# A change to a kernel

A Trainium2 kernel in raw Bass. Each change is traced through the code before it is run; then its result is given, and at the end why.

## The inputs

From the reference program:

~~~python
kernel_name = 'mk_adj_preln_d4_adj_r2_7bc2c4'
~~~

The reference program's inputs, by name, type and shape:

~~~text
x: float32 [64, 128, 256]
adj: float32 [128, 128]
L0_gnn_W: float32 [256, 256]
L0_gnn_a: float32 [512, 1]
L0_gnn_beta: float32 [1]
L1_gnn_weight: float32 [256, 256]
L1_gnn_bias: float32 [256]
L2_gnn_w3_w: float32 [256, 512]
L2_gnn_w3_b: float32 [256]
L2_gnn_u3_w: float32 [256, 256]
L2_gnn_u3_b: float32 [256]
L2_gnn_w4_w: float32 [256, 512]
L2_gnn_w4_b: float32 [256]
L2_gnn_w5_w: float32 [256, 512]
L2_gnn_w5_b: float32 [256]
L2_gnn_u5_w: float32 [256, 256]
L2_gnn_u5_b: float32 [256]
L3_gnn_Wq: float32 [256, 256]
L3_gnn_bq: float32 [256]
L3_gnn_Wk: float32 [256, 256]
L3_gnn_bk: float32 [256]
L3_gnn_Wv: float32 [256, 256]
L3_gnn_bv: float32 [256]
L3_gnn_Wo: float32 [256, 256]
L3_gnn_bo: float32 [256]
~~~

## The kernel

This version passes the check below. Parts that the changes do not touch are left out, as marked.

~~~python
import numpy as np
import concourse.bass as bass
from concourse import mybir
from contextlib import ExitStack
F32 = mybir.dt.float32
F32R = mybir.dt.float32r
ACT = mybir.ActivationFunctionType
ALU = mybir.AluOpType
AX = mybir.AxisListType
B, N, D = 64, 128, 256
GB = 4
G = B // GB
C = D // 128
TOK = GB * N
H, HD = 8, 32
HR = 128 // HD
EPS = 1e-5
AHEAD = 4
# ... lines 19 to 23 left out
def need(eng, sem, value):
    if not isinstance(value, int) or value > 0:
        eng.wait_ge(sem, value)
def settle(eng, settled):
    eng.sem_inc(settled, 1)
# ... lines 29 to 36 left out
def exists(g, end=G):
    return not isinstance(g, int) or g < end
def bcast(ap, n):
    return ap.unsqueeze(2).to_broadcast([ap.shape[0], ap.shape[1], n])
def bcast_mid(ap, n):
    return ap.unsqueeze(1).to_broadcast([ap.shape[0], n, ap.shape[1]])
class Chip:
    pass
def rows_of(w):
    return w.rearrange("(c p) d -> p c d", p=128)
def column_of(v):
# ... lines 48 to 53 stand in the diff
        sem = lambda n: ctx.enter_context(nc.semaphore(n))
        a_bc = sb("a_bc", [128, 2, D])
        wa_prod = sb("wa_prod", [128, 2, C, D])
        not_adj = sb("not_adj", [128, N])
        bank = ctx.enter_context(nc.psum_tensor("prep_bank", [128, 512], F32))
        adj_landed, w_landed, cleared, ident_ready, transposed, evacuated, mask_half, prod_ready, wa_ready = map(sem, (
            'adj_landed', 'w_landed', 'cleared', 'ident_ready', 'transposed', 'evacuated', 'mask_half', 'prod_ready',
            'wa_ready'))
# ... lines 62 to 75 stand in the diff
            pool.memset(c.eps[:], EPS).then_inc(cleared, 1)
            pool.memset(c.power[:], -0.5).then_inc(cleared, 1)
            pool.memset(c.minus[:], -1.0).then_inc(cleared, 1)
            pool.wait_ge(cleared, 1)
            pool.affine_select(out=c.ident[:], in_=c.ident[:], compare_op=ALU.not_equal, fill=1.0,
                               base=0, pattern=[[-1, N]], channel_multiplier=1).then_inc(ident_ready, 1)
            pool.memset(c.v_aug[:], 1.0).then_inc(cleared, 1)
        @block.tensor
        def _(pe):
            pe.wait_ge(ident_ready, 1)
            pe.wait_ge(adj_landed, 16)
            pe.transpose(bank[:, 0:N], c.adj[:], c.ident[:]).then_inc(transposed, 1)
        @block.scalar
        def _(act):
            act.wait_ge(transposed, 1)
            act.activation(c.adjT[:], bank[:, 0:N], ACT.Copy).then_inc(evacuated, 1)
        @block.vector
        def _(dve):
            dve.wait_ge(adj_landed, 16)
            dve.tensor_scalar(not_adj[:], c.adj[:], -1.0, 1.0, ALU.mult, ALU.add).then_inc(mask_half, 1)
            dve.wait_ge(mask_half, 1)
            dve.tensor_scalar(c.mask[:], not_adj[:], -1e9, None, ALU.mult).then_inc(mask_half, 1)
            dve.wait_ge(w_landed, 3 * 16)
            for k in range(2):
                dve.tensor_tensor(wa_prod[:, k], c.W0[:], bcast_mid(a_bc[:, k, :], C), ALU.mult).then_inc(prod_ready, 1)
            dve.wait_ge(prod_ready, 2)
            dve.tensor_reduce(c.wa[:], wa_prod[:], AX.X, ALU.add).then_inc(wa_ready, 1)
class Norm:
    def __init__(self, nc, ctx, tag):
        sb = lambda n, s: ctx.enter_context(nc.sbuf_tensor(tag + n, s, F32))
        sem = lambda n: ctx.enter_context(nc.semaphore(tag + n))
        self.stats, self.mv = sb("stats", [128, GB, 6]), sb("mv", [128, GB, 2])
        self.ve, self.neg = sb("ve", [128, GB]), sb("neg", [128, GB])
        self.stats_ready, self.aggregated, self.taken = sem("stats_ready"), sem("aggregated"), sem("taken")
        self.rstd_ready, self.factors_ready = sem("rstd_ready"), sem("factors_ready")
# ... lines 111 to 121 left out
def norm_factors(pool, c, norm, g):
    at = bass.ds(g * GB, GB)
    pool.wait_ge(norm.aggregated, g * GB + GB)
    need(pool, norm.factors_ready, g)
    pool.tensor_tensor(norm.ve[:], norm.mv[:, :, 1], c.eps[:], ALU.add).then_inc(norm.taken, 1)
    pool.tensor_tensor(norm.neg[:], norm.mv[:, :, 0], c.minus[:], ALU.mult).then_inc(norm.taken, 1)
    pool.wait_ge(norm.taken, g * 2 + 2)
# ... lines 129 to 135 stand in the diff
        sem = lambda n: ctx.enter_context(nc.semaphore("l0_" + n))
        bank = lambda n: ctx.enter_context(nc.psum_tensor("l0_" + n, [128, 512], F32))
        xn = [sb(f"xn{p}", [128, GB, D]) for p in range(2)]
        hT = [sb(f"hT{p}", [128, C, TOK]) for p in range(2)]
        hw = [sb(f"hw{p}", [128, GB, D]) for p in range(2)]
        bhw = [sb(f"bhw{p}", [128, GB, D]) for p in range(2)]
        leak, e, prob = sb("leak", [128, GB, N]), sb("e", [128, GB, N]), sb("prob", [128, GB, N])
        probT = sb("probT", [128, TOK])
# ... lines 144 to 154 stand in the diff
            'normed', 'rows_ready', 'rows_taken', 't_ready', 'hT_ready', 's_ready', 'w_ready', 'hw_ready', 'bhw_ready', 'leak_ready', 'lrelu_ready', 'e_ready',
# ... lines 156 to 161 stand in the diff
                pe.wait_ge(normed, g * GB + GB)
                need(pe, hT_ready, g * C)
                for k in range(C):
                    for b in range(GB):
                        last = pe.transpose(pT[k][:, b * N:b * N + N], xn[p][:, b, k * 128:k * 128 + 128], c.ident[:])
                    last.then_inc(t_ready, 1)
            def token_rows(g, p):
                pe.wait_ge(hT_ready, g * C + C)
# ... lines 170 to 173 left out
            def scores(g):
# ... lines 175 to 178 left out
                last.then_inc(s_ready, 1)
# ... lines 180 to 187 left out
            def turn_probs(g):
                pe.wait_ge(prob_ready, g * GB + GB)
                need(pe, probT_ready, g)
                for b in range(GB):
                    last = pe.transpose(pP[:, b * N:b * N + N], prob[:, b, :], c.ident[:])
                last.then_inc(pt_ready, 1)
            def attend(g, p):
                pe.wait_ge(probT_ready, g + 1)
                pe.wait_ge(hw_ready, g * 2 + 2)
                need(pe, u_ready, g * GB)
                for b in range(GB):
                    last = pe.matmul(pO[b // 2][:, (b % 2) * D:(b % 2) * D + D], probT[:, b * N:b * N + N],
# ... lines 200 to 205 stand in the diff
                if exists(g + 2):
                    turn_tokens(g + 2, p)
                turn_probs(g)
# ... lines 209 to 214 stand in the diff
            scores(0)
# ... lines 216 to 221 stand in the diff
                act.wait_ge(norm_in.factors_ready, g + 1)
                need(act, t_ready, (g - 1) * C)
                for b in range(GB):
                    i = g * GB + b
                    act.activation(xn[p][:, b, :], c.x[:, bass.ds(i, 1), :].rearrange("p a d -> p (a d)"), ACT.Relu,
                                   bias=c.nmr[:, bass.ds(i, 1)], scale=c.rstd[:, bass.ds(i, 1)]).then_inc(normed, 1)
            def take_hT(g, p):
                for k in range(C):
                    act.wait_ge(t_ready, g * C + k + 1)
                    act.activation(hT[p][:, k, :], pT[k][:], ACT.Copy).then_inc(hT_ready, 1)
            def take_rows(g):
                act.wait_ge(rows_ready, g + 1)
                need(act, s_ready, g)
                for rows, one, other in ((rows_a, 0, 1), (rows_b, 1, 0)):
                    act.activation(rows[:], pS[0:2, :], ACT.Identity, scale=c.ident[0:2, one:one + 1],
                                   bias=c.ident[0:2, other:other + 1]).then_inc(rows_taken, 1)
            def take_scores(g):
                act.wait_ge(s_ready, g + 1)
                need(act, lrelu_ready, g)
                act.mul(leak[:].rearrange("p a b -> p (a b)"), pS[:], 0.2).then_inc(leak_ready, 1)
            def take_hw(g, p):
                need(act, o_ready, (g - 1) * 2)
                need(act, bhw_ready, g - 1)
                for k in range(2):
                    act.wait_ge(w_ready, g * 2 + k + 1)
                    act.activation(hw[p][:, 2 * k:2 * k + 2, :].rearrange("p a b -> p (a b)"), pW[k][:], ACT.Copy
                                   ).then_inc(hw_ready, 1)
            def take_probT(g):
                act.wait_ge(pt_ready, g + 1)
                need(act, o_ready, g * 2)
                act.activation(probT[:], pP[:], ACT.Copy).then_inc(probT_ready, 1)
# ... lines 253 to 257 left out
                    act.activation(prob[:, b, :], e[:, b, :], ACT.Exp, bias=top[:, b:b + 1],
                                   accum_out=total[:, b:b + 1]).then_inc(prob_ready, 1)
            def elu_exp(g):
# ... lines 261 to 266 stand in the diff
                if exists(g + 2):
                    take_hT(g + 2, p)
                if exists(g + 1):
                    take_scores(g + 1)
                if not isinstance(g, int) or g > 0:
                    elu_exp(g - 1)
                take_probT(g)
                if exists(g + 3):
# ... lines 275 to 281 stand in the diff
            take_rows(0)
            take_scores(0)
            take_hT(1, 1)
            norm(2, 0)
# ... lines 286 to 292 stand in the diff
                pool.wait_ge(hw_ready, g * 2 + 2)
                need(pool, u_ready, (g - 1) * GB)
# ... lines 295 to 307 stand in the diff
            for g in range(AHEAD):
# ... lines 309 to 314 stand in the diff
            flat = lambda ap: ap.rearrange("p a b -> p (a b)")
            def masked_scores(g):
                dve.wait_ge(leak_ready, g + 1)
                need(dve, prob_ready, g * GB)
                dve.tensor_tensor(flat(e[:]), pS[:], flat(leak[:]), ALU.max).then_inc(lrelu_ready, 1)
                dve.wait_ge(lrelu_ready, g + 1)
                dve.tensor_tensor(e[:], e[:], bcast_mid(c.adj[:], GB), ALU.mult).then_inc(e_ready, 1)
                dve.wait_ge(e_ready, g + 1)
                dve.tensor_reduce(top[:], e[:], AX.X, ALU.max, negate=True).then_inc(top_ready, 1)
            def invert_totals(g):
                dve.wait_ge(prob_ready, g * GB + GB)
                need(dve, u_ready, g * GB)
# ... lines 327 to 333 stand in the diff
                    dve.wait_ge(o_ready, g * 2 + b // 2 + 1)
# ... lines 335 to 340 stand in the diff
                dve.scalar_tensor_tensor(flat(ex[:]), flat(u[:]), 0.0, flat(ex[:]), ALU.max, ALU.add
                                         ).then_inc(elu_ready, 1)
                dve.wait_ge(elu_ready, g + 1)
                xg = flat(c.x[:, bass.ds(g * GB, GB), :])
                dve.scalar_tensor_tensor(xg, flat(ex[:]), -1.0, xg, ALU.add, ALU.add).then_inc(x_ready, 1)
            def body(g, p):
                if exists(g + 1):
                    masked_scores(g + 1)
                invert_totals(g)
# ... lines 350 to 355 stand in the diff
                    norm_statistics(dve, c, norm_in, g + AHEAD)
                if isinstance(g, int) and g == PEEL - 1:
                    for later in range(g + 1 + AHEAD, G):
                        dve.wait_ge(c.x_landed[later], 16)
# ... lines 360 to 365 stand in the diff
            masked_scores(0)
            over_groups(dve, body, peel=PEEL)
# ... lines 368 to 415 stand in the diff
                need(act, z_ready, (g - 1) * 2)
                for k in range(C):
                    act.wait_ge(y_ready, g * C + k + 1)
                    act.activation(yT[p][0][:, k, :], pY[p][k][:], ACT.Copy).then_inc(y_hi_ready, 1)
            def normed(g, p):
                need(act, y_ready, (g - 1) * C)
                for b in range(GB):
                    i = g * GB + b
                    act.activation(h[p][:, b, :], c.x[:, bass.ds(i, 1), :].rearrange("p a d -> p (a d)"), ACT.Relu,
                                   bias=c.nmr[:, bass.ds(i, 1)], scale=c.rstd[:, bass.ds(i, 1)]).then_inc(h_ready, 1)
            def body(g, p):
                if exists(g + 2):
# ... lines 428 to 473 stand in the diff
                pe.wait_ge(h_ready, g * GB + GB)
                need(pe, y_lo_ready, (g - 1) * C)
                for k in range(C):
                    for b in range(GB):
                        last = pe.matmul(pY[p][k][:, b * N:b * N + N], h[p][:, b, k * 128:k * 128 + 128], c.adjT[:],
                                         start=True, stop=True)
                    last.then_inc(y_ready, 1)
            def project(g, p):
                pe.wait_ge(y_hi_ready, g * C + C)
                pe.wait_ge(y_lo_ready, g * C + C)
                need(pe, x_ready, (g - 1) * 2)
                for b in range(GB):
# ... lines 486 to 492 stand in the diff
            def body(g, p):
                if exists(g + 1):
# ... lines 495 to 513 stand in the diff
                for k in range(C):
                    dve.wait_ge(y_hi_ready, g * C + k + 1)
                    dve.tensor_tensor(yT[p][1][:, k, :], pY[p][k][:], yT[p][0][:, k, :].bitcast(F32), ALU.subtract
                                      ).then_inc(y_lo_ready, 1)
            def body(g, p):
                if exists(g + 1):
                    take_y(g + 1, 1 - p)
                dve.wait_ge(biased, g + 1)
                for k in range(2):
                    dve.wait_ge(z_ready, g * 2 + k + 1)
                    xk = c.x[:, bass.ds(g * GB + 2 * k, 2), :].rearrange("p a b -> p (a b)")
                    dve.tensor_tensor(xk, pZ[p][k][:], xk, ALU.add).then_inc(x_ready, 1)
                dve.wait_ge(x_ready, g * 2 + 2)
# ... lines 527 to 536 stand in the diff
        sb = lambda n, s, d=F32: ctx.enter_context(nc.sbuf_tensor("l2_" + n, s, d))
        bank = lambda n: ctx.enter_context(nc.psum_tensor("l2_" + n, [128, 512], F32))
        nat = sb("nat", [128, GB, D])
        hT = [sb(f"hT{q}", [128, C, TOK]) for q in range(2)]
        hT_s = [[sb(f"hT_{n}{q}", [128, C, TOK], F32R) for n in ("hi", "lo")] for q in range(2)]
# ... lines 542 to 545 left out
        pR, pZ, pH, pT = ([bank(f"p{n}{k}") for k in range(C)] for n in "RZHT")
        (h0_ready, nat_ready, t_ready, hT0_ready, hT_hi_ready, hT_lo_ready, a_ready, a_hi_ready,
         a_lo_ready, r_ready, z_ready, hv_ready, r_sig, rsum_ready, zsum_ready, z_sig, hv_tanh, rh_ready, rh_hi_ready, rh_lo_ready, d_ready,
         zd_ready, new_h, f_ready, x_ready) = (
            ctx.enter_context(nc.semaphore("l2_" + n)) for n in (
# ... lines 551 to 553 left out
        block = ctx.enter_context(nc.Block())
        flat = lambda ap: ap.rearrange("p a b -> p (a b)")
# ... lines 556 to 578 left out
        def _(pe):
# ... lines 580 to 585 left out
            def back_to_nodes(q, ready):
                for half in range(2):
                    for b in (2 * half, 2 * half + 1):
                        for k in range(C):
                            at = (b % 2) * D + k * 128
# ... lines 591 to 656 left out
        def _(act):
# ... lines 658 to 720 left out
        def _(pool):
            with pool.Fori(0, G) as g:
                norm_factors(pool, c, norm, g)
        @block.vector
        def _(dve):
# ... lines 726 to 761 left out
            def turn(j, pos):
# ... lines 763 to 778 left out
                for co in range(C):
                    dve.wait_ge(rsum_ready, K * C + co + 1)
                    dve.wait_ge(z_ready, K * C + co + 1)
                    dve.tensor_tensor(z[:, co, :], pZ[co][:], rsum[:, co, :], ALU.add).then_inc(zsum_ready, 1)
                if nxt:
                    take_gathered(*nxt)
                if prev and last_step(prev[1]):
                    dve.wait_ge(x_ready, g * 2 + 2)
# ... lines 787 to 792 left out
            dve.wait_ge(x_ready, G * 2)
            norm_statistics(dve, c, norm, G - 1)
def layer3(nc, c, out):
    UB = GB // 2
    with ExitStack() as ctx:
        sb = lambda n, s, d=F32: ctx.enter_context(nc.sbuf_tensor("l3_" + n, s, d))
        bank = lambda n: ctx.enter_context(nc.psum_tensor("l3_" + n, [128, 512], F32))
# ... lines 800 to 810 left out
        pT = [bank(f"pT{k}") for k in range(2)]
        pJ = [bank(f"pJ{k}") for k in range(2)]
        (normed, biased, t_ready, hT_hi_ready, hT_lo_ready, q_ready, qT_ready, k_ready, kT_ready, v_ready, v_taken,
         s_ready, masked, top_ready, shifted, prob_ready, pt_ready, probT_ready, pv_ready, rtotal_ready, o_ready,
         ot_ready, oT_hi_ready, oT_lo_ready, w_ready, x_ready, stored) = (
            ctx.enter_context(nc.semaphore("l3_" + n)) for n in (
# ... lines 817 to 820 left out
        block = ctx.enter_context(nc.Block())
        flat = lambda ap: ap.rearrange("p a b -> p (a b)")
# ... lines 823 to 833 left out
        def _(pe):
# ... lines 835 to 854 left out
            def values(g):
                for b in range(GB):
                    if b % 2 == 0:
                        need(pe, o_ready, (2 * g - 1) * UB + b // 2 + 1)
                    todo = [(k, wi, mi) for k in range(C) for wi, mi in ((0, 0), (0, 1), (1, 0))]
                    for n, (k, wi, mi) in enumerate(todo):
                        last = pe.matmul(pJ[b // 2][:, (b % 2) * D:(b % 2) * D + D], hT[mi][:, k, b * N:b * N + N],
                                         c.wv[wi][:, k, :], start=(n == 0), stop=(n == len(todo) - 1))
                    if b % 2:
                        last.then_inc(v_ready, 1)
            def scores(g, e):
# ... lines 866 to 880 stand in the diff
                    for b in range(UB):
                        last = pe.transpose(pT[1][:, (k * UB + b) * N:(k * UB + b) * N + N],
                                            o[:, b, k * 128:k * 128 + 128], c.ident[:])
                last.then_inc(ot_ready, 1)
            def project_outputs(U):
                pe.wait_ge(oT_hi_ready, U * C + C)
                pe.wait_ge(oT_lo_ready, U * C + C)
                for b in range(UB):
# ... lines 889 to 893 left out
            def probabilities(g, e, heads):
                U = 2 * g + e
                for r in heads:
                    pe.wait_ge(prob_ready, U * HR + r + 1)
                    if r == 1:
                        need(pe, oT_lo_ready, U * C)
                    if r >= 2:
                        pe.wait_ge(probT_ready, U * HR + r - 1)
# ... lines 902 to 904 left out
            def attend(g, e, b):
                U = 2 * g + e
                for r in range(HR):
                    if b == 0:
                        pe.wait_ge(probT_ready, U * HR + r + 1)
                    for k in range(C):
                        at, m = (k * HR + r) * (HD + 1), b * C + k
# ... lines 912 to 947 left out
        def _(act):
            def take_tokens(g):
                for k in range(C):
                    act.wait_ge(t_ready, g * C + k + 1)
                    act.activation(hT[0][:, k, :], pT[k][:], ACT.Relu).then_inc(hT_hi_ready, 1)
            def take_queries_and_keys(g):
# ... lines 954 to 957 left out
                for k in range(C):
                    act.wait_ge(k_ready, g * C + k + 1)
                    act.activation(kT[:, k, :], pJ[k][:], ACT.Identity, bias=c.bk[:, k:k + 1]).then_inc(kT_ready, 1)
# ... lines 961 to 1001 left out
        def _(pool):
            def shift(g, e):
                U = 2 * g + e
                for r in range(HR):
                    pool.wait_ge(top_ready, U * HR + r + 1)
                    pool.tensor_tensor(logit[:, r], logit[:, r], bcast(top[:, r], N), ALU.subtract).then_inc(shifted, 1)
            def bias(g):
                pool.wait_ge(normed, g * GB + GB)
                xg = c.x[:, bass.ds(g * GB, GB), :]
                pool.tensor_tensor(xg, xg, bcast_mid(c.bias3[:], GB), ALU.add).then_inc(biased, 1)
            def turn(g, e):
                nxt = coming(g, e)
                if nxt:
                    shift(*nxt)
                if e == 0 and exists(g + 1):
                    bias(g + 1)
            bias(0)
            shift(0, 0)
            over_turns(pool, turn)
        @block.vector
        def _(dve):
            def norm(g):
                need(dve, t_ready, g * C)
                for b in range(GB):
                    i = g * GB + b
                    dve.tensor_scalar(xn[:, b, :], flat(c.x[:, bass.ds(i, 1), :]), c.rstd[:, bass.ds(i, 1)],
                                      c.nmr[:, bass.ds(i, 1)], ALU.mult, ALU.add).then_inc(normed, 1)
            def take_tokens(g):
                for k in range(C):
                    dve.wait_ge(hT_hi_ready, g * C + k + 1)
                    dve.scalar_tensor_tensor(hT[1][:, k, :], pT[k][:], 0.0, hT[0][:, k, :].bitcast(F32),
                                             ALU.max, ALU.subtract).then_inc(hT_lo_ready, 1)
            def mask_and_top(g, e):
                U = 2 * g + e
                def mask(r):
                    dve.wait_ge(s_ready, U * HR + r + 1)
                    need(dve, prob_ready, (U - 1) * HR + r + 1)
                    dve.tensor_tensor(logit[:, r], pS[r][:].rearrange("p (m n) -> p m n", n=N),
                                      bcast_mid(c.mask[:], UB * C), ALU.add).then_inc(masked, 1)
                mask(0)
                for r in range(HR):
                    if r + 1 < HR:
                        mask(r + 1)
                    dve.wait_ge(masked, U * HR + r + 1)
                    dve.tensor_reduce(top[:, r], logit[:, r], AX.X, ALU.max).then_inc(top_ready, 1)
            def outputs(U):
                for b in range(UB):
                    heads = pJ[b][:, 0:H * (HD + 1)].rearrange("p (h d) -> p h d", d=HD + 1)
                    dve.wait_ge(pv_ready, U * UB + b + 1)
                    dve.reciprocal(rtotal[:, b, :].unsqueeze(2), heads[:, :, HD:HD + 1]).then_inc(rtotal_ready, 1)
                    dve.wait_ge(rtotal_ready, U * UB + b + 1)
                    need(dve, ot_ready, U)
                    dve.tensor_tensor(o[:, b, :].rearrange("p (h d) -> p h d", d=HD), heads[:, :, 0:HD],
                                      bcast(rtotal[:, b, :], HD), ALU.mult).then_inc(o_ready, 1)
            def take_outputs(U):
                dve.wait_ge(oT_hi_ready, U * C + C)
                for k in range(C):
                    dve.scalar_tensor_tensor(oT[1][:, k, :], pT[1][:, k * UB * N:(k + 1) * UB * N], c.bv[:, k:k + 1],
                                             oT[0][:, k, :].bitcast(F32), ALU.add, ALU.subtract).then_inc(oT_lo_ready, 1)
            def add_outputs(U, at, g):
                dve.wait_ge(w_ready, U + 1)
                dve.wait_ge(biased, g + 1)
                xu = flat(c.x[:, bass.ds(at, UB), :])
                dve.tensor_tensor(xu, pJ[1][:], xu, ALU.add).then_inc(x_ready, 1)
# ... lines 1066 to 1087 left out
        def _(sp):
            with sp.Fori(0, 2 * G) as U:
                sp.wait_ge(x_ready, U + 1)
                sp.dma_start(out[bass.ds(U * UB, UB)].rearrange("b n d -> n b d"), c.x[:, bass.ds(U * UB, UB), :]
                             ).then_inc(stored, 16)
            sp.wait_ge(stored, 2 * G * 16)
def build(nc, t, out):
    c = Chip()
    with ExitStack() as ctx:
        c.x = ctx.enter_context(nc.sbuf_tensor("x_stream", [128, B, D], F32))
        sb = lambda n, s, d=F32: ctx.enter_context(nc.sbuf_tensor(n, s, d))
        pair = lambda n, s: (sb(n + "_hi", s, F32R), sb(n + "_lo", s, F32R))
        c.ident, c.adj, c.adjT, c.mask = (sb(n, [128, N]) for n in ("ident", "adj", "adjT", "mask"))
        c.beta = sb("beta", [128, 1])
        c.eps, c.power, c.minus = (sb(n, [128, GB]) for n in ("eps", "power", "minus"))
        c.x_landed = [ctx.enter_context(nc.semaphore(f"x_landed{g}")) for g in range(G)]
# ... lines 1104 to 1118 stand in the diff
    import concourse.bacc as bacc
    from concourse.bass_utils import run_bass_kernel_spmd
    nc = bacc.Bacc("TRN2", target_bir_lowering=False, num_devices=1)
# ... lines 1122 to 1129 left out
~~~

## The check

Each version is built for the chip and then run in the instruction-level simulator with its race detector on. The run must end, and the outputs must be finite and agree with the reference within bounds. A version can fail by a data race, a semaphore race, a deadlock, NaN or inf, wrong values, a read of memory that it has not written, or a refusal by the build. The simulator fills memory that was never written with NaN and refuses most reads of bytes that still belong to an earlier tile.

## Change 1, to the kernel above

~~~diff
--- before.py
+++ after.py
@@ -48,6 +48,9 @@
     return v.rearrange("(c p) -> p c", p=128)
 def row_of(v, k):
     return v.rearrange("(a n) -> a n", a=1).to_broadcast([128, k])
+def load_x(sp, t, c, g):
+    sp.dma_start(c.x[:, g * GB:(g + 1) * GB, :],
+                 t['x'][g * GB:(g + 1) * GB].rearrange("b n d -> n b d")).then_inc(c.x_landed[g], 16)
 def prepare(nc, t, c):
     with ExitStack() as ctx:
         sb = lambda n, s, d=F32: ctx.enter_context(nc.sbuf_tensor(n, s, d))
@@ -62,14 +65,14 @@
         block = ctx.enter_context(nc.Block())
         @block.sync
         def _(sp):
+            load_x(sp, t, c, 0)
             sp.dma_start(c.adj[:], t['adj']).then_inc(adj_landed, 16)
             sp.dma_start(a_bc[:].rearrange("p a b -> p (a b)"),
                          row_of(t['L0_gnn_a'].rearrange("n a -> (n a)"), 2 * D)).then_inc(w_landed, 16)
             sp.dma_start(c.W0[:], rows_of(t['L0_gnn_W'])).then_inc(w_landed, 16)
             sp.dma_start(c.beta[:], row_of(t['L0_gnn_beta'], 1)).then_inc(w_landed, 16)
-            for g in range(G):
-                sp.dma_start(c.x[:, g * GB:(g + 1) * GB, :],
-                             t['x'][g * GB:(g + 1) * GB].rearrange("b n d -> n b d")).then_inc(c.x_landed[g], 16)
+            for g in range(1, AHEAD):
+                load_x(sp, t, c, g)
         @block.gpsimd
         def _(pool):
             pool.memset(c.ident[:], 0.0).then_inc(cleared, 1)
@@ -129,7 +132,7 @@
     pool.tensor_tensor(c.rstd[:, at], norm.ve[:], c.power[:], ALU.pow).then_inc(norm.rstd_ready, 1)
     pool.wait_ge(norm.rstd_ready, g + 1)
     pool.tensor_tensor(c.nmr[:, at], norm.neg[:], c.rstd[:, at], ALU.mult).then_inc(norm.factors_ready, 1)
-def layer0(nc, c):
+def layer0(nc, t, c):
     PEEL = AHEAD + 2
     with ExitStack() as ctx:
         sb = lambda n, s, d=F32: ctx.enter_context(nc.sbuf_tensor("l0_" + n, s, d))
@@ -144,11 +147,25 @@
         rows_a, rows_b = sb("rows_a", [2, TOK]), sb("rows_b", [2, TOK])
         top, total, rtotal = sb("top", [128, GB]), sb("total", [128, GB]), sb("rtotal", [128, GB])
         u, low, ex = sb("u", [128, GB, D]), sb("low", [128, GB, D]), sb("ex", [128, GB, D])
+        w_raw = {k: sb(f"raw_{k}", [128, C, 2 * D]) for k in ('w3', 'w4', 'w5')}
+        u_raw = {k: sb(f"raw_{k}", [128, C, D]) for k in ('u3', 'u5')}
+        b_raw = {k: sb(f"raw_{k}", [128, C]) for k in ('w3_b', 'w4_b', 'w5_b', 'u3_b', 'u5_b', 'bq')}
+        gated = [(u_raw['u3'], c.u3), (u_raw['u5'], c.u5), (w_raw['w5'], c.w5), (w_raw['w4'], c.w4),
+                 (w_raw['w3'], c.w3)]
+        straight = [('L3_gnn_Wq', c.wq), ('L3_gnn_Wk', c.wk), ('L3_gnn_Wv', c.wv), ('L3_gnn_Wo', c.wo),
+                    ('L1_gnn_weight', c.W1)]
+        straight_raw = [sb(k, [128, C, D]) for k, _ in straight]
+        biases = 4 + len(b_raw)
         norm_in, norm_out = Norm(nc, ctx, "l0_in_"), Norm(nc, ctx, "l0_out_")
         pT = [bank("pT0"), bank("pT1")]
         pW = [bank("pW0"), bank("pW1")]
         pS, pP = bank("pS"), bank("pP")
         pO = [bank("pO0"), bank("pO1")]
+        turned = [pT[0], pT[1], pW[0], pW[1], pT[0]]
+        (straight_landed, gated_landed, biases_landed, sums_ready, turned_ready, gated_hi, gated_lo, straight_hi,
+         straight_lo, biases_ready, last_bhw_ready) = map(sem, (
+            'straight_landed', 'gated_landed', 'biases_landed', 'sums_ready', 'turned_ready', 'gated_hi', 'gated_lo',
+            'straight_hi', 'straight_lo', 'biases_ready', 'last_bhw_ready'))
         (normed, rows_ready, rows_taken, t_ready, hT_ready, s_ready, w_ready, hw_ready, bhw_ready, leak_ready, lrelu_ready, e_ready, top_ready,
          prob_ready, total_ready, rtotal_ready, pt_ready, probT_ready, o_ready, u_ready, low_ready, ex_ready,
          elu_ready, x_ready) = map(sem, (
@@ -156,6 +173,22 @@
             'top_ready', 'prob_ready', 'total_ready', 'rtotal_ready', 'pt_ready', 'probT_ready', 'o_ready',
             'u_ready', 'low_ready', 'ex_ready', 'elu_ready', 'x_ready'))
         block = ctx.enter_context(nc.Block())
+        @block.sync
+        def _(sp):
+            for g in range(AHEAD, G):
+                load_x(sp, t, c, g)
+            for k, w in [*w_raw.items(), *u_raw.items()]:
+                sp.dma_start(w[:], rows_of(t[f'L2_gnn_{k}_w'])).then_inc(gated_landed, 16)
+            for (k, _), raw in zip(straight, straight_raw):
+                sp.dma_start(raw[:], rows_of(t[k])).then_inc(straight_landed, 16)
+            for k, v in b_raw.items():
+                source = t['L3_gnn_bq'] if k == 'bq' else t[f'L2_gnn_{k}']
+                sp.dma_start(v[:], column_of(source), allow_slow_non_contiguous=True).then_inc(biases_landed, 16)
+            for k, v in (('bk', c.bk), ('bv', c.bv)):
+                sp.dma_start(v[:], column_of(t[f'L3_gnn_{k}']), allow_slow_non_contiguous=True
+                             ).then_inc(biases_landed, 16)
+            sp.dma_start(c.bias1[:], row_of(t['L1_gnn_bias'], D)).then_inc(biases_landed, 16)
+            sp.dma_start(c.bias3[:], row_of(t['L3_gnn_bo'], D)).then_inc(biases_landed, 16)
         @block.tensor
         def _(pe):
             def turn_tokens(g, p):
@@ -200,6 +233,22 @@
                                      hw[p][:, b, :], start=True, stop=True)
                     if b % 2:
                         last.then_inc(o_ready, 1)
+            def turn_weights(some):
+                for n in some:
+                    if n < 2:
+                        pe.wait_ge(gated_landed, len(gated) * 16)
+                        pe.wait_ge(hT_ready, G * C)
+                    elif n < 4:
+                        pe.wait_ge(sums_ready, 4)
+                        pe.wait_ge(hw_ready, G * 2)
+                    else:
+                        pe.wait_ge(gated_lo, 1)
+                    for ci in range(C):
+                        for co in range(C):
+                            at = ci * D + co * 128
+                            last = pe.transpose(turned[n][:, at:at + 128], gated[n][0][:, co, ci * 128:ci * 128 + 128],
+                                                c.ident[:])
+                    last.then_inc(turned_ready, 1)
             def body(g, p):
                 if exists(g + 1):
                     token_rows(g + 1, 1 - p)
@@ -209,6 +258,8 @@
                 if exists(g + 1):
                     scores(g + 1)
                     project(g + 1, 1 - p)
+                if isinstance(g, int) and g >= G - 2:
+                    turn_weights((0, 1) if g == G - 2 else (2, 3))
                 attend(g, p)
             turn_tokens(0, 0)
             token_rows(0, 0)
@@ -216,6 +267,7 @@
             turn_tokens(1, 1)
             project(0, 0)
             over_groups(pe, body)
+            turn_weights((4,))
         @block.scalar
         def _(act):
             def norm(g, p):
@@ -261,6 +313,14 @@
                 act.wait_ge(low_ready, g + 1)
                 need(act, x_ready, g)
                 act.activation(ex[:], low[:], ACT.Exp).then_inc(ex_ready, 1)
+            def split_straight(n):
+                act.wait_ge(straight_landed, len(straight) * 16)
+                act.activation(straight[n][1][0][:], straight_raw[n][:], ACT.Copy).then_inc(straight_hi, 1)
+            def take_weights(some):
+                for n in some:
+                    act.wait_ge(turned_ready, n + 1)
+                    act.activation(gated[n][1][0][:].rearrange("p c d -> p (c d)"), turned[n][:], ACT.Copy
+                                   ).then_inc(gated_hi, 1)
             def body(g, p):
                 if exists(g + 1):
                     take_rows(g + 1)
@@ -275,7 +335,15 @@
                     norm(g + 3, 1 - p)
                 if exists(g + 1):
                     take_hw(g + 1, 1 - p)
+                    if isinstance(g, int) and g == G - 2:
+                        act.wait_ge(hw_ready, G * 2)
+                        act.activation(bhw[1][:], hw[1][:], ACT.Copy, scale=c.beta[:]
+                                       ).then_inc(last_bhw_ready, 1)
                     probs(g + 1)
+                if isinstance(g, int) and g >= G - 4:
+                    split_straight(g - G + 4)
+                if isinstance(g, int) and g >= G - 2:
+                    take_weights((0, 1) if g == G - 2 else (2, 3))
             norm(0, 0)
             norm(1, 1)
             take_hT(0, 0)
@@ -286,7 +354,11 @@
             take_hw(0, 0)
             probs(0)
             over_groups(act, body, peel=4)
+            split_straight(4)
             elu_exp(G - 1)
+            act.wait_ge(biases_landed, biases * 16)
+            act.mul(c.bq[:], b_raw['bq'][:], float(HD) ** -0.5).then_inc(biases_ready, 1)
+            take_weights((4,))
         @block.gpsimd
         def _(pool):
             def scale_hw(g, p):
@@ -295,13 +367,14 @@
                 settle(pool, c.settled_pool)
                 pool.tensor_scalar(bhw[p][:], hw[p][:], c.beta[:], None, ALU.mult).then_inc(bhw_ready, 1)
             def body(g, p):
-                pool.wait_ge(u_ready, g * GB + GB)
-                need(pool, ex_ready, g)
-                settle(pool, c.settled_pool)
-                pool.tensor_scalar(low[:], u[:], 0.0, None, ALU.min).then_inc(low_ready, 1)
+                if exists(g, G - 2):
+                    pool.wait_ge(u_ready, g * GB + GB)
+                    need(pool, ex_ready, g)
+                    settle(pool, c.settled_pool)
+                    pool.tensor_scalar(low[:], u[:], 0.0, None, ALU.min).then_inc(low_ready, 1)
                 if exists(g + AHEAD):
                     norm_factors(pool, c, norm_in, g + AHEAD)
-                if exists(g + 1):
+                if exists(g + 1, G - 1):
                     scale_hw(g + 1, 1 - p)
                 if not isinstance(g, int) or g > 0:
                     norm_factors(pool, c, norm_out, g - 1)
@@ -309,6 +382,13 @@
                 norm_factors(pool, c, norm_in, g)
             scale_hw(0, 0)
             over_groups(pool, body, peel=PEEL)
+            for n, (_, (hi, lo)) in enumerate(straight):
+                pool.wait_ge(straight_hi, n + 1)
+                pool.tensor_tensor(lo[:], straight_raw[n][:], hi[:].bitcast(F32), ALU.subtract
+                                   ).then_inc(straight_lo, 1)
+            pool.wait_ge(biases_landed, biases * 16)
+            for out, one, other in ((c.bz, 'w3_b', 'u3_b'), (c.br, 'w4_b', 'u3_b'), (c.bh, 'w5_b', 'u5_b')):
+                pool.tensor_tensor(out[:], b_raw[one][:], b_raw[other][:], ALU.add).then_inc(biases_ready, 1)
             norm_factors(pool, c, norm_out, G - 1)
         @block.vector
         def _(dve):
@@ -327,7 +407,10 @@
                 dve.reciprocal(rtotal[:], total[:]).then_inc(rtotal_ready, 1)
             def combine(g, p):
                 dve.wait_ge(rtotal_ready, g + 1)
-                dve.wait_ge(bhw_ready, g + 1)
+                if exists(g, G - 1):
+                    dve.wait_ge(bhw_ready, g + 1)
+                else:
+                    dve.wait_ge(last_bhw_ready, 1)
                 need(dve, low_ready, g)
                 need(dve, elu_ready, g)
                 for b in range(GB):
@@ -335,6 +418,20 @@
                     dve.scalar_tensor_tensor(u[:, b, :], pO[b // 2][:, (b % 2) * D:(b % 2) * D + D],
                                              rtotal[:, b:b + 1], bhw[p][:, b, :], ALU.mult, ALU.add
                                              ).then_inc(u_ready, 1)
+            def clip(g):
+                dve.wait_ge(u_ready, g * GB + GB)
+                dve.wait_ge(ex_ready, g)
+                dve.tensor_scalar(low[:], u[:], 0.0, None, ALU.min).then_inc(low_ready, 1)
+            def sum_halves(k):
+                w = w_raw[k]
+                dve.wait_ge(gated_landed, len(gated) * 16)
+                dve.tensor_tensor(w[:, :, 0:D], w[:, :, 0:D], w[:, :, D:2 * D], ALU.add).then_inc(sums_ready, 1)
+            def low_weights(some):
+                for n in some:
+                    dve.wait_ge(gated_hi, n + 1)
+                    hi, lo = gated[n][1]
+                    dve.tensor_tensor(flat(lo[:]), turned[n][:], flat(hi[:].bitcast(F32)), ALU.subtract
+                                      ).then_inc(gated_lo, 1)
             def residual(g):
                 dve.wait_ge(ex_ready, g + 1)
                 dve.wait_ge(u_ready, g * GB + GB)
@@ -350,6 +447,8 @@
                 if not isinstance(g, int) or g > 0:
                     residual(g - 1)
                 combine(g, p)
+                if isinstance(g, int) and g >= G - 2:
+                    clip(g)
                 if exists(g + AHEAD):
                     if isinstance(g, int):
                         dve.wait_ge(c.x_landed[g + AHEAD], 16)
@@ -360,6 +459,16 @@
                 if not isinstance(g, int) or g > 0:
                     dve.wait_ge(x_ready, g)
                     norm_statistics(dve, c, norm_out, g - 1)
+                if isinstance(g, int) and g == G - 4:
+                    sum_halves('w3')
+                    sum_halves('w4')
+                elif isinstance(g, int) and g == G - 3:
+                    sum_halves('w5')
+                    dve.wait_ge(sums_ready, 2)
+                    dve.tensor_tensor(w_raw['w3'][:, :, 0:D], w_raw['w3'][:, :, 0:D], w_raw['w4'][:, :, 0:D],
+                                      ALU.subtract).then_inc(sums_ready, 1)
+                elif isinstance(g, int) and g >= G - 2:
+                    low_weights((0, 1) if g == G - 2 else (2, 3))
             for g in range(AHEAD):
                 dve.wait_ge(c.x_landed[g], 16)
                 norm_statistics(dve, c, norm_in, g)
@@ -368,48 +477,20 @@
             residual(G - 1)
             dve.wait_ge(x_ready, G)
             norm_statistics(dve, c, norm_out, G - 1)
-def layer1(nc, t, c):
+            low_weights((4,))
+def layer1(nc, c):
     with ExitStack() as ctx:
         sb = lambda n, s, d=F32: ctx.enter_context(nc.sbuf_tensor("l1_" + n, s, d))
         sem = lambda n: ctx.enter_context(nc.semaphore("l1_" + n))
         bank = lambda n: ctx.enter_context(nc.psum_tensor("l1_" + n, [128, 512], F32))
         h = [sb(f"h{p}", [128, GB, D]) for p in range(2)]
         yT = [[sb(f"yT_{n}{p}", [128, C, TOK], F32R) for n in ("hi", "lo")] for p in range(2)]
-        W1_raw, W1 = sb("W1_raw", [128, C, D]), [sb(f"W1_{n}", [128, C, D], F32R) for n in ("hi", "lo")]
-        bias1 = sb("bias1", [128, D])
         norm = Norm(nc, ctx, "l1_")
-        w_raw = {k: sb(f"raw_{k}", [128, C, 2 * D]) for k in ('w3', 'w4', 'w5')}
-        u_raw = {k: sb(f"raw_{k}", [128, C, D]) for k in ('u3', 'u5')}
-        sums = {k: sb(f"sum_{k}", [128, C, D]) for k in ('w3', 'w4', 'w5')}
-        p_raw = {k: sb(f"raw_{k}", [128, C, D]) for k in ('Wq', 'Wk', 'Wv', 'Wo')}
-        b_raw = {k: sb(f"raw_{k}", [128, C]) for k in ('w3_b', 'w4_b', 'w5_b', 'u3_b', 'u5_b', 'bq')}
-        gated = [('w3', c.w3), ('w4', c.w4), ('w5', c.w5), ('u3', c.u3), ('u5', c.u5)]
-        projections = [('Wq', c.wq), ('Wk', c.wk), ('Wv', c.wv), ('Wo', c.wo)]
         pY = [[bank(f"pY{p}{k}") for k in range(C)] for p in range(2)]
         pZ = [[bank(f"pZ{p}{k}") for k in range(2)] for p in range(2)]
-        (h_ready, biased, y_ready, y_hi_ready, y_lo_ready, z_ready, x_ready, w1_landed, w1_hi, w1_lo, gated_landed,
-         projections_landed, biases_landed, sums_ready, transposed, gated_hi, gated_lo, projections_hi,
-         projections_lo, biases_ready) = map(sem, (
-            'h_ready', 'biased', 'y_ready', 'y_hi_ready', 'y_lo_ready', 'z_ready', 'x_ready', 'w1_landed', 'w1_hi',
-            'w1_lo', 'gated_landed', 'projections_landed', 'biases_landed', 'sums_ready', 'transposed', 'gated_hi',
-            'gated_lo', 'projections_hi', 'projections_lo', 'biases_ready'))
+        (h_ready, biased, y_ready, y_hi_ready, y_lo_ready, z_ready, x_ready) = map(sem, (
+            'h_ready', 'biased', 'y_ready', 'y_hi_ready', 'y_lo_ready', 'z_ready', 'x_ready'))
         block = ctx.enter_context(nc.Block())
-        @block.sync
-        def _(sp):
-            sp.dma_start(W1_raw[:], rows_of(t['L1_gnn_weight'])).then_inc(w1_landed, 16)
-            sp.dma_start(bias1[:], row_of(t['L1_gnn_bias'], D)).then_inc(w1_landed, 16)
-            for k, w in [*w_raw.items(), *u_raw.items()]:
-                sp.dma_start(w[:], rows_of(t[f'L2_gnn_{k}_w'])).then_inc(gated_landed, 16)
-            for k, w in p_raw.items():
-                sp.dma_start(w[:], rows_of(t[f'L3_gnn_{k}'])).then_inc(projections_landed, 16)
-            for k, v in b_raw.items():
-                source = t['L3_gnn_bq'] if k == 'bq' else t[f'L2_gnn_{k}']
-                sp.dma_start(v[:], column_of(source), allow_slow_non_contiguous=True).then_inc(biases_landed, 16)
-            for k, v in (('bk', c.bk), ('bv', c.bv)):
-                sp.dma_start(v[:], column_of(t[f'L3_gnn_{k}']), allow_slow_non_contiguous=True
-                             ).then_inc(biases_landed, 16)
-            sp.dma_start(c.bias3[:], row_of(t['L3_gnn_bo'], D)).then_inc(biases_landed, 16)
-            sp.wait_ge(biases_landed, (len(b_raw) + 3) * 16)
         @block.scalar
         def _(act):
             def take_y(g, p):
@@ -428,46 +509,20 @@
                     normed(g + 2, p)
                 if exists(g + 1):
                     take_y(g + 1, 1 - p)
-            act.wait_ge(w1_landed, 2 * 16)
-            act.activation(W1[0][:], W1_raw[:], ACT.Copy).then_inc(w1_hi, 1)
             normed(0, 0)
             normed(1, 1)
             take_y(0, 0)
             over_groups(act, body, peel=4)
-            act.wait_ge(projections_landed, len(projections) * 16)
-            for k, (hi, lo) in projections:
-                act.activation(hi[:], p_raw[k][:], ACT.Copy).then_inc(projections_hi, 1)
-            act.wait_ge(biases_landed, (len(b_raw) + 3) * 16)
-            act.mul(c.bq[:], b_raw['bq'][:], float(HD) ** -0.5).then_inc(biases_ready, 1)
-            for n, (_, (hi, lo)) in enumerate(gated):
-                act.wait_ge(transposed, n + 1)
-                act.activation(hi[:].rearrange("p c d -> p (c d)"), pY[n % 2][n // 2 % 2][:], ACT.Copy
-                               ).then_inc(gated_hi, 1)
         @block.gpsimd
         def _(pool):
             def body(g, p):
                 pool.wait_ge(h_ready, g * GB + GB)
                 xg = c.x[:, bass.ds(g * GB, GB), :]
-                pool.tensor_tensor(xg, xg, bcast_mid(bias1[:], GB), ALU.add).then_inc(biased, 1)
+                pool.tensor_tensor(xg, xg, bcast_mid(c.bias1[:], GB), ALU.add).then_inc(biased, 1)
                 if not isinstance(g, int) or g > 0:
                     norm_factors(pool, c, norm, g - 1)
-            pool.wait_ge(w1_landed, 2 * 16)
-            pool.wait_ge(w1_hi, 1)
-            pool.tensor_tensor(W1[1][:], W1_raw[:], W1[0][:].bitcast(F32), ALU.subtract).then_inc(w1_lo, 1)
             over_groups(pool, body)
-            pool.wait_ge(gated_landed, len(gated) * 16)
-            for k in ('w3', 'w4', 'w5'):
-                pool.tensor_tensor(sums[k][:], w_raw[k][:, :, 0:D], w_raw[k][:, :, D:2 * D],
-                                   ALU.add).then_inc(sums_ready, 1)
-            pool.wait_ge(sums_ready, 3)
-            pool.tensor_tensor(sums['w3'][:], sums['w3'][:], sums['w4'][:], ALU.subtract).then_inc(sums_ready, 1)
             norm_factors(pool, c, norm, G - 1)
-            for n, (k, (hi, lo)) in enumerate(projections):
-                pool.wait_ge(projections_hi, n + 1)
-                pool.tensor_tensor(lo[:], p_raw[k][:], hi[:].bitcast(F32), ALU.subtract).then_inc(projections_lo, 1)
-            pool.wait_ge(biases_landed, (len(b_raw) + 3) * 16)
-            for out, one, other in ((c.bz, 'w3_b', 'u3_b'), (c.br, 'w4_b', 'u3_b'), (c.bh, 'w5_b', 'u5_b')):
-                pool.tensor_tensor(out[:], b_raw[one][:], b_raw[other][:], ALU.add).then_inc(biases_ready, 1)
         @block.tensor
         def _(pe):
             def gather(g, p):
@@ -486,7 +541,7 @@
                     todo = [(k, yi, wi) for k in range(C) for yi, wi in ((0, 0), (0, 1), (1, 0))]
                     for n, (k, yi, wi) in enumerate(todo):
                         last = pe.matmul(pZ[p][b // 2][:, (b % 2) * D:(b % 2) * D + D],
-                                         yT[p][yi][:, k, b * N:b * N + N], W1[wi][:, k, :],
+                                         yT[p][yi][:, k, b * N:b * N + N], c.W1[wi][:, k, :],
                                          start=(n == 0), stop=(n == len(todo) - 1))
                     if b % 2:
                         last.then_inc(z_ready, 1)
@@ -495,19 +550,7 @@
                     gather(g + 1, 1 - p)
                 project(g, p)
             gather(0, 0)
-            pe.wait_ge(w1_lo, 1)
             over_groups(pe, body)
-            pe.wait_ge(gated_landed, len(gated) * 16)
-            pe.wait_ge(sums_ready, 4)
-            pe.wait_ge(y_lo_ready, G * C)
-            for n, (k, _) in enumerate(gated):
-                if n == 4:
-                    pe.wait_ge(gated_lo, 1)
-                for ci in range(C):
-                    for co in range(C):
-                        last = pe.transpose(pY[n % 2][n // 2 % 2][:, ci * D + co * 128:ci * D + co * 128 + 128],
-                                            sums.get(k, u_raw.get(k))[:, co, ci * 128:ci * 128 + 128], c.ident[:])
-                last.then_inc(transposed, 1)
         @block.vector
         def _(dve):
             def take_y(g, p):
@@ -527,10 +570,6 @@
                 norm_statistics(dve, c, norm, g)
             take_y(0, 0)
             over_groups(dve, body)
-            for n, (_, (hi, lo)) in enumerate(gated):
-                dve.wait_ge(gated_hi, n + 1)
-                dve.tensor_tensor(lo[:].rearrange("p c d -> p (c d)"), pY[n % 2][n // 2 % 2][:],
-                                  hi[:].bitcast(F32).rearrange("p c d -> p (c d)"), ALU.subtract).then_inc(gated_lo, 1)
 def layer2(nc, c):
     PAIRS, TURNS = G // 2, 2 * STEPS
     with ExitStack() as ctx:
@@ -866,15 +905,16 @@
                 U = 2 * g + e
                 pe.wait_ge(qT_ready, g * C + C)
                 pe.wait_ge(kT_ready, g * C + C)
-                for r in range(HR):
-                    need(pe, masked, (U - 1) * HR + r + 1)
-                    for b in range(UB):
-                        for k in range(C):
+                need(pe, masked, U * HR)
+                for b in range(UB):
+                    for k in range(C):
+                        for r in range(HR):
                             cols = slice((e * UB + b) * N, (e * UB + b) * N + N)
                             at = (b * C + k) * N
                             last = pe.matmul(pS[r][:, at:at + N], qT[r * HD:r * HD + HD, k, cols],
                                              kT[r * HD:r * HD + HD, k, cols], start=True, stop=True)
-                    last.then_inc(s_ready, 1)
+                            if b * C + k == UB * C - 1:
+                                last.then_inc(s_ready, 1)
             def turn_outputs(U):
                 pe.wait_ge(o_ready, (U + 1) * UB)
                 for k in range(C):
@@ -1104,15 +1144,16 @@
         c.rstd, c.nmr = sb("rstd", [128, B]), sb("nmr", [128, B])
         c.W0 = sb("W0", [128, C, D])
         c.wa = sb("wa", [128, 2, C])
-        c.bias3 = sb("bias3", [128, D])
+        c.bias1, c.bias3 = sb("bias1", [128, D]), sb("bias3", [128, D])
+        c.W1 = pair("W1", [128, C, D])
         c.w3, c.w4, c.w5, c.u3, c.u5 = (pair(n, [128, C, D]) for n in ("w3T", "w4T", "w5T", "u3T", "u5T"))
         c.wq, c.wk, c.wv, c.wo = (pair(n, [128, C, D]) for n in ("wq", "wk", "wv", "wo"))
         c.bz, c.br, c.bh, c.bq, c.bk, c.bv = (sb(n, [128, C]) for n in ("bz", "br", "bh", "bq", "bk", "bv"))
         c.v_aug = sb("v_aug", [128, GB, H, HD + 1])
         c.settled_dve, c.settled_pool = (ctx.enter_context(nc.semaphore(n)) for n in ("settled_dve", "settled_pool"))
         prepare(nc, t, c)
-        layer0(nc, c)
-        layer1(nc, t, c)
+        layer0(nc, t, c)
+        layer1(nc, c)
         layer2(nc, c)
         layer3(nc, c, out)
 def kernel(**inputs):
~~~

### Trace

**Step 1. Hunks, in order.**
- `load_x` added: DMA of group g into `c.x`, `c.x_landed[g]` += 16.
- `prepare`: x loads limited to groups 0..3.
- `layer0(nc, t, c)`: new buffers `w_raw`, `u_raw`, `b_raw`, `straight_raw`, lists `gated` and `straight`, `turned` (pT0, pT1, pW0, pW1, pT0), eleven semaphores, and an sp block with x groups 4..15, weights and biases.
- PE: `turn_weights` for groups 14 and 15 and after the loop.
- ACT: `split_straight`, `take_weights`, the last `bhw`, `c.bq`.
- Pool: no `low` for 14 and 15, no `scale_hw(15)`; straight lows and bias sums at the end.
- DVE: `clip`, `sum_halves`, `low_weights`, `last_bhw_ready`.
- `layer1`: all weight work removed, `c.W1` and `c.bias1` read.
- `layer3` scores: r becomes the innermost loop, one wait on `masked`.
- `build`: `c.bias1`, `c.W1`.

**Step 2. SBUF in layer 0.** Persistent bytes per partition: x 65536, four [N] tensors 2048, W0 2048, biases 2048, W1 4096, gated 20480, projections 16384, v_aug 4224, rstd/nmr 512: about 117.4 KB plus small ones. Layer 0 held 32768 + 6144 + 2048 + 4096 + 12288 = 57344. New raws: 12288 + 4096 + 10240 = 26624. The sum is near 201,900, against about 208 KiB. It fits by over 10 KiB. Layers 2 and 3 carry 5 KiB more, but their totals cannot be formed from the printed lines. PSUM in layer 0 stays at eight banks.

**Step 3. x loads.** Does any read of x[g] precede its load? DVE waits `c.x_landed[g]` for 0..3, then `c.x_landed[g + AHEAD]` for integer g. At g = 5 it waits for 10..15 before the loop. ACT's read of x follows `norm_in.factors_ready`, which follows the statistics. Each load has its own semaphore, so no shared count is met by another DMA.

**Step 4. Weight DMAs.** `gated_landed`: 3 + 2 DMAs, waited at 5·16 = 80. `straight_landed`: 5, waited at 80. `biases_landed`: 6 + 2 + 2 = 10, and `biases` = 4 + 6 = 10, waited at 160 by ACT and Pool. Only full totals are waited, as the Trainium skill's DMA page requires. Keys match the removed code.

**Step 5. Are the tail groups integers?** `over_groups` is left out. Symbolic g makes `exists` true, so ACT's `g + 3` needs 13..15 unrolled, and pairs starting at an even group give 12..15. DVE's `g + 4` needs 12..15. PE's `g + 2` needs 14, 15. These cover every new `isinstance` branch, given that the earlier version passed with those bounds.

**Step 6. `low_ready` with two producers.** Pool makes increments 1..14, DVE 15 and 16. Can DVE's 15th arrive before Pool's 14th? `clip(14)` waits `ex_ready` >= 14, raised by `elu_exp(13)`, which waits `low_ready` >= 14. So Pool's 14th is first, and ACT has read `low`. `clip(15)` waits `ex_ready` >= 15, after `elu_exp(14)`, which waits 15. `u_ready` 60 and 64 cover the read of u. Order is fixed.

**Step 7. The last `bhw`.** In ACT body(14), `take_hw(15, 1)` brings `hw_ready` to 32, and ACT waits for 32 before it reads `hw[1]`. The write to `bhw[1]` must follow combine(13). `elu_exp(13)` ran earlier in this body and waited `low_ready` 14; Pool's 14th waited `u_ready` 56, all of combine(13). Closed transitively. combine(15) uses p = 1 and waits `last_bhw_ready`. `take_hw(15)` wants `bhw_ready` 14 and Pool reaches 15; nothing asks for 16. The operand `scale=c.beta[:]` is a [128,1] pointer, which ACTIVATE takes by the ScalarE page; bias is left at default. beta landed in `prepare` under w_landed 48. Whether the builder limits Copy's scale is not visible.

**Step 8. Sums.** DVE at 12: w3 → 1, w4 → 2. At 13: w5 → 3, wait 2, subtract → 4. w3 and w4 are the first two increments of one in-order queue, so 2 means both. The in-place output coincides exactly with the first input. PE waits 4 before w5, w4, and w3 follows later on the same queue.

**Step 9. Turned banks.** n = 0, 1 write pT0, pT1 after `hT_ready` >= 32, thus after `take_hT(15)`. n = 2, 3 write pW0, pW1 after `hw_ready` >= 32. n = 4 rewrites pT0 after `gated_lo` >= 1, which follows `gated_hi` 1 and DVE's read. ACT reads after `turned_ready` n+1, DVE after `gated_hi` n+1, so no two engines share a bank at once. The offset `ci * D + co * 128` with source `[:, co, ci*128]` equals the removed form, and the w sources use columns 0:D, where the sums lie.

**Step 10. Deadlock in the tail.** PE body(14): rows(15), turn_probs(14), scores(15), project(15), weights 0,1, attend(14). ACT body(14) does rows(15), scores(15), exp(13), probT(14), hw(15), bhw, probs(15), then weights 0,1: each producer is already issued by PE, by Pool or by DVE. DVE: combine(14), needing attend(14), whose `probT_ready` 15 precedes ACT's weights; clip(14), then lows 0,1. Body 15: ACT `elu_exp(14)` needs `clip(14)`, done; `take_probT(15)` needs o_ready 30; PE turns probs(15), weights 2,3, attend(15). DVE residual(14) needs ex 15, then combine, clip, lows. After the loop PE needs `gated_lo` 1, ACT `elu_exp(15)` needs `low_ready` 16 and x_ready 15, and DVE `residual(15)` needs ex 16; weight 4 follows. Pool waits `straight_hi` 1..5, none depending on Pool's tail; norm factors 14 came before it. No cycle.

**Step 11. Straight weights.** ACT calls n = 0..3 at 12..15, then 4. Pool's read of the raw follows `straight_hi`, which follows the landing. `c.W1` is entry 4. Layer 1's removed `w1_lo` and `w1_landed` waits have no surviving users; the writes are in layer 0's Block, as the other persistent weights crossed blocks before.

**Step 12. Layer 3 scores.** The old r = 3 wait was (U-1)·4+4 = U·4, the new single wait. masked of U-1 depends on s_ready of U-1, so waiting earlier cannot close a cycle. At b = 1, k = 1, product 3 = UB·C−1, each r increments once in order 0..3, so count U·4+r+1 means pS[r] is complete. Row tiles r go to different banks pS[r], so the tiling collision on the PSUM page does not arise. DVE reads pS[r] only after its last matmul. Each matmul is a single start/stop at its own columns.

**Step 13. Weighing.** No fault follows from the printed lines. The riskiest new access is ACT's write of `bhw[1]`, closed by `elu_exp`'s `act.wait_ge(low_ready, g + 1)` through Pool's `u_ready` wait. What remains uncertain is the space in layer 2 or 3 and a builder rule on Copy. The forecast is a pass.

Verdict before the run: it passes the check (chance of passing: 84 in 100).

### Result

The version passed the check.

## Why change 1 passed

A near version failed with a semaphore race:

~~~text
SemaphoreRace: Activation (I-947) increments semaphore 155:l0_bhw_ready from 15 to 16 and is not ordered after DVE (I-2283)'s wait for it >= 15, which can be met by Pool (I-1357) (incremented it to 15) and also by this update: on hardware the wait may pass after either.
~~~

From that version to this one:

~~~diff
--- before.py
+++ after.py
@@ -164,7 +164,7 @@
         turned = [pT[0], pT[1], pW[0], pW[1], pT[0]]
         (straight_landed, gated_landed, biases_landed, sums_ready, turned_ready, gated_hi, gated_lo, straight_hi,
-         straight_lo, biases_ready) = map(sem, (
+         straight_lo, biases_ready, last_bhw_ready) = map(sem, (
             'straight_landed', 'gated_landed', 'biases_landed', 'sums_ready', 'turned_ready', 'gated_hi', 'gated_lo',
-            'straight_hi', 'straight_lo', 'biases_ready'))
+            'straight_hi', 'straight_lo', 'biases_ready', 'last_bhw_ready'))
         (normed, rows_ready, rows_taken, t_ready, hT_ready, s_ready, w_ready, hw_ready, bhw_ready, leak_ready, lrelu_ready, e_ready, top_ready,
          prob_ready, total_ready, rtotal_ready, pt_ready, probT_ready, o_ready, u_ready, low_ready, ex_ready,
@@ -338,5 +338,6 @@
                     if isinstance(g, int) and g == G - 2:
                         act.wait_ge(hw_ready, G * 2)
-                        act.activation(bhw[1][:], hw[1][:], ACT.Copy, scale=c.beta[:]).then_inc(bhw_ready, 1)
+                        act.activation(bhw[1][:], hw[1][:], ACT.Copy, scale=c.beta[:]
+                                       ).then_inc(last_bhw_ready, 1)
                     probs(g + 1)
                 if isinstance(g, int) and g >= G - 4:
@@ -407,5 +408,8 @@
             def combine(g, p):
                 dve.wait_ge(rtotal_ready, g + 1)
-                dve.wait_ge(bhw_ready, g + 1)
+                if exists(g, G - 1):
+                    dve.wait_ge(bhw_ready, g + 1)
+                else:
+                    dve.wait_ge(last_bhw_ready, 1)
                 need(dve, low_ready, g)
                 need(dve, elu_ready, g)
~~~

The place most easily broken is the last group's `bhw`, whose producer moves from Pool to ACT. Pool's `scale_hw` now runs for groups 0 to 14 only (`if exists(g + 1, G - 1)`), so `bhw_ready` ends at 15 with Pool as its sole incrementer. ACT's copy signals `last_bhw_ready`, and `combine` waits for that only at group 15; every other group waits `bhw_ready, g + 1`.

The near version let ACT increment `bhw_ready` too. The message says DVE's wait for >= 15, which is combine(14), could be met by Pool's increment to 15 or by ACT's update from 15 to 16, with nothing ordering ACT's update after that wait. ACT's update waits for `hw_ready` 32 and, through `low_ready` 14, for combine(13), but neither for combine(14) nor for Pool's increment to 15. The separate semaphore removes that. The rule comes from the message: an increment that could meet an earlier wait must be ordered after it or after the increments that the wait counted.

`low_ready` also has two producers, Pool to 14 and DVE for 15 and 16, yet stays sound. `clip(14)` runs after `dve.wait_ge(ex_ready, g)`, ACT's `elu_exp(13)` raises that only after `low_ready` 14, and on DVE's queue the wait in `combine(14)` for 14 precedes `clip(14)`, and the wait in `combine(15)` for 15 precedes `clip(15)`. `clip(15)` in turn waits `ex_ready` 15, which `elu_exp(14)` raises only after `low_ready` 15.

On a chip. No chip run of this version is shown, and a pass in the simulator leaves that open.

The trace in hindsight. Step 7 decided it: "combine(15) uses p = 1 and waits `last_bhw_ready`", with "nothing asks for 16"; step 6 closed `low_ready`, which has two producers and is waited on. It never asked why a separate semaphore was needed, which the near run shows.

Step 2's count holds: xn, hT, hw and bhw, each 2 x 4096, give 32768, and rows_a and rows_b (2048 each) are the 4096. The listed parts add to 117,376 + 57,344 + 26,624 = 201,344, and both Norm sets (160 bytes each) and the small tiles bring that near the stated 201,900.

Steps 5 and 10 rested on the left-out `over_groups`. The pass settles the doubts on space and on Copy's scale for the build.

To carry over. When one group's work moves to another engine, check each semaphore that would then have two incrementers: for every earlier wait it could meet, the new engine's increment must be ordered after the wait or after the increments that the wait counted, or it needs its own semaphore.
